# A change to a kernel

A Trainium2 kernel in Tile for eight cores. Each change is traced through the code before it is run; then its result is given, and at the end why.

## The inputs

From the reference program:

~~~python
kernel_name = 'mk_flamingo_gated_d1_seqx_r4_d23034'
~~~

The reference program's inputs, by name, type and shape, before any split over the cores:

~~~text
x: bfloat16 [32, 128, 256]
ctx_1024: bfloat16 [32, 128, 256]
g_xattn: bfloat16 [1]
g_ffn: bfloat16 [1]
L0_xattn_Wi: bfloat16 [256, 256]
L0_xattn_bi: bfloat16 [256]
L0_xattn_Wg: bfloat16 [256, 256]
L0_xattn_bg: bfloat16 [256]
L0_xattn_A: bfloat16 [256, 256]
L0_xattn_Bm: bfloat16 [256, 256]
L0_xattn_Wo: bfloat16 [256, 256]
L0_xattn_bo: bfloat16 [256]
L0_xattn_decay: bfloat16 [1, 16, 1]
L0_ffn_w_shared_in: bfloat16 [256, 512]
L0_ffn_w_shared_out: bfloat16 [256, 256]
L0_ffn_w1_shared: bfloat16 [256, 512]
L0_ffn_w2: bfloat16 [8, 256, 256]
L0_ffn_w_gate: bfloat16 [256, 8]
L0_ffn_gate_bias: bfloat16 [8]
~~~

## The kernel

This version passes the check below.

~~~python
import contextlib
import functools
import random
from concourse import mybir
import concourse.bass as bass
dt = mybir.dt
ACT = mybir.ActivationFunctionType
OP = mybir.AluOpType
AX = mybir.AxisListType
BF, F32, F16 = dt.bfloat16, dt.float32, dt.float16
NR = 4
TW = 32
SW = [8, 6, 5, 4]
OFF = [0, 1, 2, 3]
TOL = 2.0 ** -8
LAT = {("t", "s"): 197, ("t", "v"): 196, ("t", "g"): 200, ("v", "t"): 149, ("v", "g"): 155, ("v", "s"): 128,
       ("s", "t"): 174, ("s", "v"): 150, ("s", "g"): 180, ("g", "s"): 69, ("g", "v"): 70, ("g", "t"): 90,
       ("v", "v"): 127, ("g", "g"): 101, ("s", "s"): 150}
HOT = 5000
PHASE = 1640
TRIES = 60
FULL = 3
HOLD = 7
FILL = 0.8
STAG = 2600
class Plan:
    ENG = ("tensor", "scalar", "vector", "gpsimd")
    def __init__(self, nc):
        self.nc, self.ops, self.live, self.seen, self.ready, self.hold = nc, [], True, {}, {}, set()
        for e in self.ENG + ("either",):
            setattr(self, e, PlanEngine(self, e))
    @staticmethod
    def span(ap):
        size = mybir.dt.size(ap.dtype)
        pat = list(ap.ap)
        idx = [ap.offset % pat[0][0]]
        for st, n in pat[1:]:
            idx = [i + st * j for i in idx for j in (range(n) if st else (0,))]
        mask, w = 0, max(size // 2, 1)
        for i in idx:
            b = i * size // 2
            mask |= ((1 << w) - 1) << b
        return ap.tensor.name, mask
    def call(self, alts, outs, ins, whole=False, tail=0, rows=1):
        eng, fn, dur = alts[0]
        if not self.live:
            fn()
            return
        i = len(self.ops)
        deps, acc = set(self.hold), []
        t0 = 0
        for lst, wr in ((ins, False), (outs, True)):
            for ap in lst:
                nm, mask = self.span(ap)
                if wr and whole:
                    mask = (1 << 1024) - 1
                acc.append((nm, mask, wr))
                t0 = max(t0, self.ready.get(nm, 0))
        for nm, mask, wr in acc:
            for j, m2, w2 in self.seen.setdefault(nm, []):
                if j != i and (wr or w2) and mask & m2:
                    deps.add(j)
        for nm, mask, wr in acc:
            self.seen[nm].append((i, mask, wr))
        self.ops.append(dict(eng=eng, fn=fn, deps=deps, dur=dur, alts=alts, t0=t0, tail=tail, rows=rows))
    def lat(self, j, i):
        return LAT.get((self.ops[j]["eng"][0], self.ops[i]["eng"][0]), 0)
    def order(self, free, seed, eps):
        ops, n, lat = self.ops, len(self.ops), self.lat
        rnd = random.Random(seed)
        prio = [0.0] * n
        for i in reversed(range(n)):
            d = ops[i]["dur"] / (1.95 if ops[i]["eng"] == "tensor" else 1)
            prio[i] = d + rnd.random() * eps + max([ops[i]["tail"]] + [prio[k] + lat(i, k) for k in self.succ[i]])
        left = [len(o["deps"]) for o in ops]
        at = [o["t0"] for o in ops]
        pool = {e: [] for e in self.ENG}
        def add(i):
            for alt in ops[i]["alts"]:
                pool[alt[0]].append(i)
        for i in range(n):
            o = ops[i]
            o["eng"], o["fn"], o["dur"] = o["alts"][0]
            if not left[i]:
                add(i)
        free, done, start = dict(free), [], [0] * n
        while len(done) < n:
            best = None
            for e in self.ENG:
                mine = []
                for i in pool[e]:
                    alts = ops[i]["alts"]
                    ends = [max(free[x], at[i]) + d for x, _, d in alts]
                    if len(alts) == 1 or alts[ends.index(min(ends))][0] == e:
                        mine.append(i)
                if not mine:
                    continue
                now = max(free[e], min(at[i] for i in mine))
                i = max((i for i in mine if at[i] <= now), key=lambda i: (prio[i], -i))
                if best is None or now < best[0]:
                    best = (now, i, e)
            st, i, e = best
            for alt in ops[i]["alts"]:
                pool[alt[0]].remove(i)
                if alt[0] == e:
                    ops[i]["eng"], ops[i]["fn"], ops[i]["dur"] = alt
            d = ops[i]["dur"]
            if e == "tensor":
                d = d / (1.2 if st < HOT else 1.95)
            start[i] = st
            free[e] = st + d
            done.append(i)
            for k in self.succ[i]:
                at[k] = max(at[k], st + d + lat(i, k))
                left[k] -= 1
                if not left[k]:
                    add(k)
        done.sort(key=lambda i: start[i])
        return done, [(o["eng"], o["fn"], o["dur"]) for o in ops]
    def replay(self, seq, free, junk):
        ops, free = self.ops, dict(free)
        end, fills = [0] * len(ops), {}
        rate, cols, tick = [1.2, 1.2], [0, 1700], 8192 / 2.4
        def run(st, n, rows):
            k = int((st - PHASE) // tick) + 1
            while len(rate) <= k:
                hot = cols[-1] >= 3060
                rate.append((2.4 if rate[-1] == 1.2 else 1.95) if hot else 1.2)
                cols.append(0)
            cols[k] += n * rows
            return st + n / rate[k]
        for i in seq:
            o = ops[i]
            e = o["eng"]
            r = max([o["t0"]] + [end[j] + self.lat(j, i) for j in o["deps"]])
            if e == "tensor":
                t = free[e]
                for _ in range(junk.get(i, 0)):
                    t = run(t, 128, 1)
                st = max(t, r)
                n = int((r - free[e] - 40) * FILL / (128 / rate[min(len(rate) - 1, int((st - PHASE) // tick) + 1)]))
                if n > 0:
                    fills[i] = min(n, 60)
                end[i] = run(st, o["dur"], o["rows"])
            else:
                end[i] = max(free[e], r) + o["dur"]
            free[e] = end[i]
        return max(end[i] + o["tail"] for i, o in enumerate(ops)), fills
    def issue(self, free, fill):
        self.succ = [[] for _ in self.ops]
        for i, o in enumerate(self.ops):
            for j in o["deps"]:
                self.succ[j].append(i)
        best = None
        for seed in range(TRIES):
            seq, where = self.order(free, seed, 0 if seed == 0 else 100 * (1 + seed % 8))
            junk = {}
            for _ in range(4):
                cost, more = self.replay(seq, free, junk)
                if best is None or cost < best[0]:
                    best = (cost, seq, junk, where)
                junk = more
        for i in best[1]:
            if i in best[2]:
                fill(best[2][i])
            best[3][i][1]()
        self.live = False
def duration(eng, meth, a, k, outs, ins, aps, ptr):
    cols = max(x.free_size() for x in outs + ins) if eng != "tensor" else aps[2].free_size()
    psum = any(x.space == bass.MemoryType.PSUM for x in ins)
    half = all(mybir.dt.size(x.dtype) == 2 for x in outs[:1] + ins) and not psum
    if eng == "tensor":
        dur = cols * (4 if aps[1].dtype == F32 else 1)
    elif eng == "scalar":
        dur = (51 if psum else 93) + 93 * min(ptr, 1) + 0.833 * cols
    elif eng == "vector":
        per = 0.52 if half or (meth in ("tensor_scalar", "tensor_copy") and not psum) else 1.04
        if meth == "tensor_scalar" and all(mybir.dt.size(x.dtype) == 2 for x in (outs + ins)[:2]):
            per = 0.52
        if "scan" in meth:
            per = 2.08
        if meth in ("tensor_reduce", "bn_stats"):
            per = 1.04
        dur = 67 + per * cols + (63 * ptr if meth != "tensor_reduce" and cols > 1 else 0)
    elif OP.pow in a:
        dur = 505
    else:
        dur = {"tensor_scalar": 170, "tensor_tensor": 140, "tensor_copy": 115}.get(meth, 100) + 2.2 * cols
    return dur
class PlanEngine:
    def __init__(self, plan, eng):
        self.plan, self.eng = plan, eng
    def __getattr__(self, meth):
        plan, eng = self.plan, self.eng
        def op(*a, **k):
            aps = [x for x in list(a) + list(k.values()) if isinstance(x, bass.AP)]
            outs = [aps[0]] + ([k["accum_out"]] if "accum_out" in k else [])
            ins = [x for x in aps[1:] if not any(x is o for o in outs)]
            whole, rows = False, 1
            ptr = sum(1 for x in ins if x.free_size() == 1)
            if meth == "matmul":
                whole = k.get("start", False)
            elif meth == "transpose":
                whole = True
            alts = []
            for e in ("vector", "gpsimd") if eng == "either" else (eng,):
                alts.append((e, functools.partial(getattr(getattr(plan.nc, e), meth), *a, **k),
                             duration(e, meth, a, k, outs, ins, aps, ptr)))
            if meth == "matmul":
                rows = aps[1].shape[0] / 128
            plan.call(alts, outs, ins, whole, rows=rows)
        return op
def input_shard_spec():
    b8 = (("core_a", "core_b", "hbm"), None, None)
    return {"x": b8, "ctx_1024": b8}
def kernel(tc, ins, outs):
    nc = tc.nc
    out = outs[0]
    with contextlib.ExitStack() as es:
        cp = es.enter_context(tc.tile_pool(name="cp", bufs=1))
        psz = es.enter_context(tc.tile_pool(name="psz", bufs=1, space=bass.MemoryType.PSUM))
        R = Plan(nc)
        tiles = {}
        def tl(name, shape, dtype=F32):
            if name not in tiles:
                tiles[name] = cp.tile(shape, dtype, name=name)
            return tiles[name]
        Z = [psz.tile([128, 512], F32, name=f"Z{c}") for c in range(NR)]
        T = [psz.tile([128, 512], F32, name=f"T{i}") for i in range(4)]
        def bank(t, shape, dtype=F32, at=0):
            n = 1
            for d in shape:
                n *= d
            v = (t[:] if dtype is F32 else t[:].bitcast(dtype))[:, at:at + n]
            if len(shape) == 1:
                return v
            names = "abc"[:len(shape)]
            return v.rearrange(f"p ({' '.join(names)}) -> p {' '.join(names)}",
                               **dict(zip(names[1:], shape[1:])))
        x_d, c_d = ins["x"], ins["ctx_1024"]
        xt = [cp.tile([128, 256], BF, name=f"xt{c}") for c in range(NR)]
        ct = [cp.tile([128, 256], BF, name=f"ct{c}") for c in range(NR)]
        wn = {k: cp.tile([128, 2, 256], BF, name="n" + k) for k in ("Wi", "Wg", "A", "Bm", "Wo")}
        wsi = cp.tile([128, 2, 512], BF, name="wsi")
        w1 = cp.tile([128, 2, 512], BF, name="w1")
        wso = cp.tile([128, 2, 256], BF, name="wso")
        w2 = cp.tile([128, 2, 8, 256], BF, name="w2")
        wgt = cp.tile([128, 2, 8], BF, name="wgt")
        wgh = cp.tile([128, 2, 8], BF, name="wgh")
        bias = cp.tile([128, 256], BF, name="bias")
        bo = cp.tile([1, 256], BF, name="bo")
        bos = cp.tile([128, 256], F16, name="bos")
        gbias = cp.tile([1, 8], BF, name="gbias")
        gbh = cp.tile([128, 8], BF, name="gbh")
        dec = cp.tile([128, 2], BF, name="dec")
        bgc = cp.tile([128, 2], BF, name="bgc")
        bgh = cp.tile([128, 2], F32, name="bgh")
        g2 = cp.tile([128, 2], BF, name="g2")
        idf = cp.tile([128, 128], F32, name="idf")
        idb = cp.tile([128, 128], BF, name="idb")
        idh = cp.tile([128, 128], F16, name="idh")
        zw = cp.tile([128, 512], BF, name="zw")
        onesh = cp.tile([128, 128], F16, name="onesh")
        iot = cp.tile([128, 2, 8], dt.uint32, name="iot")
        act0 = cp.tile([128, 1], F32, name="act0")
        mhalf = cp.tile([128, 1], F32, name="mhalf")
        ms = contextlib.ExitStack()
        ms.enter_context(tc.manual_schedule())
        nc.vector.memset(act0[:], 0.0)
        nc.gpsimd.memset(bias[:], 0.0)
        nc.vector.memset(idf[:], 0.0)
        nc.gpsimd.affine_select(out=idf[:], in_=idf[:], compare_op=OP.not_equal, fill=1.0, base=0,
                                pattern=[[-1, 128]], channel_multiplier=1)
        nc.vector.memset(zw[:], 0.0)
        nc.vector.tensor_copy(idb[:], idf[:])
        nc.vector.tensor_copy(idh[:], idf[:])
        junk = cp.tile([128, 1], F32, name="junk")
        tg = cp.tile([128, 2], F32, name="tg")
        onesq = cp.tile([128, 128], BF, name="onesq")
        def load_tok(eng, dst, src, c):
            eng.dma_start(out=dst[:], in_=src[:, TW * c:TW * (c + 1), :].rearrange("b t d -> t b d"))
        def load_w(eng, dst, key, n):
            eng.dma_start(out=dst[:], in_=ins[key][:, :].rearrange("(k p) n -> p k n", p=128))
        load_w(nc.scalar, wn["Wi"], "L0_xattn_Wi", 256)
        load_w(nc.scalar, wn["Wg"], "L0_xattn_Wg", 256)
        nc.scalar.activation(junk[:], act0[:], ACT.Silu)
        for c in range(2):
            load_tok(nc.sync, ct[c], c_d, c)
            load_tok(nc.sync, xt[c], x_d, c)
        load_w(nc.sync, wn["Bm"], "L0_xattn_Bm", 256)
        load_w(nc.sync, wn["A"], "L0_xattn_A", 256)
        for c in range(2, NR):
            load_tok(nc.sync, ct[c], c_d, c)
            load_tok(nc.sync, xt[c], x_d, c)
        dsrc = ins["L0_xattn_decay"]
        for k in range(2):
            nc.gpsimd.dma_start(
                out=dec[:, k:k + 1],
                in_=dsrc[0, 8 * k:8 * k + 8, 0:1].unsqueeze(1).broadcast_to([8, 16, 1]))
        nc.gpsimd.dma_start(out=bias[0:1, :], in_=ins["L0_xattn_bi"][:].unsqueeze(0))
        nc.gpsimd.dma_start(out=bgc[:], in_=ins["L0_xattn_bg"][:].rearrange("(k p) -> p k", p=128))
        nc.gpsimd.memset(mhalf[:], -0.5)
        nc.gpsimd.memset(onesh[:], 1.0)
        load_w(nc.sync, wn["Wo"], "L0_xattn_Wo", 256)
        nc.sync.dma_start(out=g2[:, 0:1], in_=ins["g_xattn"][:].unsqueeze(0).broadcast_to([128, 1]))
        nc.sync.dma_start(out=g2[:, 1:2], in_=ins["g_ffn"][:].unsqueeze(0).broadcast_to([128, 1]))
        nc.sync.dma_start(out=gbias[0:1, :], in_=ins["L0_ffn_gate_bias"][:].unsqueeze(0))
        load_w(nc.sync, wgt, "L0_ffn_w_gate", 8)
        nc.sync.dma_start(out=bo[0:1, :], in_=ins["L0_xattn_bo"][:].unsqueeze(0))
        load_w(nc.sync, wsi, "L0_ffn_w_shared_in", 512)
        load_w(nc.sync, w1, "L0_ffn_w1_shared", 512)
        load_w(nc.sync, wso, "L0_ffn_w_shared_out", 256)
        for k in range(2):
            nc.sync.dma_start(
                out=w2[:, k, :, :],
                in_=ins["L0_ffn_w2"][:, 128 * k:128 * k + 128, :].rearrange("e p c -> p e c"))
        nc.vector.memset(onesq[:], 1.0)
        nc.gpsimd.memset(bos[:], 0.0)
        nc.gpsimd.memset(gbh[:], 0.0)
        nc.gpsimd.iota(iot[:], pattern=[[0, 2], [1, 8]], base=0, channel_multiplier=0)
        def warm(n, cols=512):
            for _ in range(n):
                nc.tensor.matmul(T[3][:, 0:cols], zw[:, 0:128], zw[:, 0:cols], start=True, stop=True)
        warm(6)
        for t, at in [(ct[0], 3050), (xt[0], 3150), (wn["Wi"], 4300), (wn["Wg"], 3800), (ct[1], 4300), (xt[1], 4800),
                      (wn["Bm"], 5200), (wn["A"], 5600), (ct[2], 6100), (xt[2], 6700), (ct[3], 7200), (xt[3], 7800),
                      (dec, 4500), (bias, 5500), (bgc, 6000), (wn["Wo"], 8200), (g2, 9000), (gbias, 9500),
                      (wgt, 10000), (wsi, 10500), (w1, 11000), (wso, 12000), (w2, 15000)]:
            R.ready[t[:].tensor.name] = at
        TT = {}
        def make_wt(key, dty, scale, eng, t):
            p = bank(t, (2, 256), BF)
            for ec in range(2):
                for dc in range(2):
                    R.tensor.transpose(p[:, dc, 128 * ec:128 * ec + 128],
                                       wn[key][:, ec, 128 * dc:128 * dc + 128], idb[:])
            t = TT[key] = tl("T" + key, [128, 2, 256], dty)
            if eng is R.scalar:
                R.scalar.activation(t[:], p, ACT.Copy, scale=scale)
            else:
                R.vector.tensor_scalar(t[:], p, scale, None, OP.mult)
        G = tl("G", [128, 2, 512], F16)
        du = tl("du", [128, 2, 512], F16)
        uu = [tl(f"uu{i}", [128, 2, 128 * FULL], F16) for i in range(2)]
        ds = tl("ds", [128, 2, 512], F16)
        sw = [tl(f"sw{i}", [128, 2, 512], F16) for i in range(2)]
        sf = tl("sf", [128, 2, 512], F16)
        rprev = [None]
        def layernorm_stats(src, nm):
            st = tl("bst" + nm, [128, 6], F32)
            R.vector.bn_stats(st[:], src)
            mv = tl("bmv" + nm, [128, 2], F32)
            R.vector.bn_aggr(mv[:], st[:])
            rs = tl("brs" + nm, [128, 1], F32)
            R.gpsimd.tensor_scalar(rs[:], mv[:, 1:2], 1e-5, None, OP.add)
            R.gpsimd.tensor_tensor(rs[:], rs[:], mhalf[:], OP.pow)
            return mv, rs
        decf = tl("decf", [128, 2], F32)
        Da = tl("Da", [128, 2, 4, TW], F32)
        def head(c):
            w = slice(128 * c, 128 * c + 128)
            def t32(nm, dty=F32):
                return tl(f"{nm}{c}", [128, 2, 128], dty)
            kv = tl(f"kv{c}", [128, 2, 4, TW], F32)
            r = tl(f"r{c}", [128, 2, 4, TW], F32)
            pc = bank(Z[c], (2, 128), BF)
            for k in range(2):
                R.tensor.transpose(pc[:, k, :], ct[c][:, 128 * k:128 * k + 128], idb[:])
            yield
            for k in range(2):
                R.scalar.activation(kv[:, k, :, :].rearrange("p b t -> p t b"),
                                     pc[:, k, :].rearrange("p (t b) -> p t b", b=4), ACT.Square)
            mv, rs = layernorm_stats(xt[c][:], f"q{c}")
            if c == 0:
                R.vector.tensor_copy(decf[:], dec[:])
                for k in range(2):
                    R.vector.tensor_copy(Da[:, k, :, :].rearrange("p b t -> p (b t)"),
                                          decf[:, k:k + 1].broadcast_to([128, 4 * TW]))
                R.vector.memset(Da[:, :, :, 0:1], 0.0)
            yield
            if c > 0:
                for k in range(2):
                    R.vector.scalar_tensor_tensor(
                        kv[:, k, :, 0:1], rprev[0][:, k, :, TW - 1:TW], decf[:, k:k + 1],
                        kv[:, k, :, 0:1], OP.mult, OP.add)
            R.vector.tensor_tensor_scan(r[:].rearrange("p k b t -> p (k b t)"),
                                         Da[:].rearrange("p k b t -> p (k b t)"),
                                         kv[:].rearrange("p k b t -> p (k b t)"), 0.0, OP.mult, OP.add)
            rprev[0] = r
            q = tl(f"q{c}", [128, 256], F32)
            if c % 2 == 0:
                R.vector.tensor_scalar(q[:], xt[c][:], mv[:, 0:1], rs[:], OP.subtract, OP.mult)
            else:
                nb = tl(f"nb{c}", [128, 1], F32)
                R.gpsimd.tensor_scalar(nb[:], mv[:, 0:1], rs[:], -1.0, OP.mult, OP.mult)
                R.scalar.activation(q[:], xt[c][:], ACT.Identity, bias=nb[:], scale=rs[:])
            pq = bank(Z[c], (2, 128))
            for k in range(2):
                R.tensor.transpose(pq[:, k, :], q[:, 128 * k:128 * k + 128], idf[:])
            yield
            ret, rh, rl = t32("ret"), t32("rh", BF), t32("rl", BF)
            for k in range(2):
                R.vector.tensor_tensor(ret[:, k, :].rearrange("p (t b) -> p t b", b=4),
                                        pq[:, k, :].rearrange("p (t b) -> p t b", b=4),
                                        r[:, k, :, :].rearrange("p b t -> p t b"), OP.mult)
            R.scalar.copy(rh[:], ret[:])
            pin, pg = (bank(T[c % 3], (2, 128), F32, 256 * i) for i in range(2))
            def mm(ps, X, W, start=False, stop=False):
                for k in range(2):
                    for m in range(2):
                        R.tensor.matmul(ps[:, m, :], TT[W][:, k, 128 * m:128 * m + 128], X[:, k, :],
                                         start=start and k == 0 and m == 0, stop=stop and k == 1,
                                         skip_group_check=True)
            for m in range(2):
                R.tensor.matmul(pin[:, m, :], bias[:, 128 * m:128 * m + 128], onesq[:],
                                 start=(m == 0), stop=False, skip_group_check=True)
            mm(pin, rh, "Wi")
            R.either.tensor_tensor(rl[:], ret[:], rh[:], OP.subtract)
            mm(pin, rl, "Wi", stop=True)
            yield
            ih, il = t32("ih", BF), t32("il", BF)
            R.scalar.copy(ih[:], pin)
            R.vector.tensor_tensor(il[:], pin, ih[:], OP.subtract)
            mm(pg, ih, "Wg", start=True)
            mm(pg, il, "Wg", stop=True)
            def zadd(X, W, start=False):
                for k in range(2):
                    for m in range(2):
                        R.tensor.matmul(z[c][m], TT[W][:, k, 128 * m:128 * m + 128], X[:, k, :],
                                         start=start and k == 0 and m == 0, stop=True,
                                         skip_group_check=True)
            zadd(ih, "Bm", True)
            zadd(il, "Bm")
            yield
            th, cc, ch, cl = t32("th"), t32("cc"), t32("ch", BF), t32("cl", BF)
            for m in range(2):
                R.scalar.activation(th[:, m, :], pg[:, m, :], ACT.Tanh, bias=bgh[:, m:m + 1], scale=0.5)
            R.vector.scalar_tensor_tensor(cc[:], th[:], 1.0, pin, OP.subtract, OP.mult, reverse0=True)
            R.scalar.copy(ch[:], cc[:])
            R.either.tensor_scalar(G[:, :, w], th[:], 1.0, None, OP.add)
            R.either.tensor_tensor(cl[:], cc[:], ch[:], OP.subtract)
            zadd(ch, "A")
            zadd(cl, "A")
            yield
            b0 = 128 * c
            u = uu[OFF[c] % 2] if c < FULL else du
            for m in range(2) if c == 0 else (slice(0, 2),):
                R.scalar.activation(sw[0][:, m, w], z[0][m] if c == 0 else zt(c), ACT.Tanh)
                R.vector.tensor_tensor(u[:, m, b0 + 4:b0 + 128], G[:, m, b0 + 4:b0 + 128],
                                       sw[0][:, m, b0:b0 + 124], OP.mult)
            yield
        def join(c):
            b0 = 128 * c
            u = uu[OFF[c] % 2] if c < FULL else du
            R.vector.tensor_tensor(u[:, :, b0:b0 + 4], G[:, :, b0:b0 + 4], sw[cur[c - 1] % 2][:, :, b0 - 4:b0], OP.mult)
        def zt(c):
            return bank(Z[c], (2, 128))
        z = [[zt(c)[:, m, :] for m in range(2)] for c in range(NR)]
        badm = tl("badm", [128, NR + 3], F32)
        R.gpsimd.memset(badm[:], 0.0)
        sbd = tl("sbd", [128, 2, 16], F16)
        cur = [0] * NR
        def sweep(c, final, bnd, j):
            cur[c] += 1
            i = cur[c]
            b0, b1 = 128 * c, 128 * c + 128
            a = 4 * i if c == 0 else 0
            lo = b0 + a
            if final and c > 0:
                R.gpsimd.tensor_copy(sbd[:, :, 4 * c:4 * c + 4], sw[cur[c - 1] % 2][:, :, b0 - 4:b0])
            old, new = sw[(i - 1) % 2], sw[i % 2]
            if c < FULL:
                parts = [("nA", uu[j % 2])] if i > 1 else []
                parts.append(("A", uu[(j - 1) % 2]))
            else:
                parts = [("A", du)]
            for W, u in parts:
                for k in range(2):
                    for m in range(2):
                        R.tensor.matmul(z[c][m][:, a:128], TT[W][:, k, 128 * m:128 * m + 128], u[:, k, lo:b1],
                                        start=False, stop=True, skip_group_check=True)
            if final:
                if c == 0:
                    for m in range(2):
                        R.scalar.activation(sf[:, m, b0:b1], z[c][m], ACT.Tanh)
                else:
                    R.scalar.activation(sf[:, :, b0:b1], zt(c), ACT.Tanh)
                return
            hi = b1 + 4 if bnd else b1
            if c < FULL:
                u = uu[j % 2]
                h2 = hi if c + 1 < FULL else b1
                for m in range(2) if c == 0 else (slice(0, 2),):
                    R.scalar.activation(new[:, m, lo:b1], z[c][m][:, a:128] if c == 0 else zt(c), ACT.Tanh)
                    R.vector.tensor_tensor(u[:, m, lo + 4:h2], G[:, m, lo + 4:h2], new[:, m, lo:h2 - 4], OP.mult)
                if bnd and c + 1 == FULL:
                    e = slice(b1 - 4, b1)
                    R.vector.tensor_tensor(ds[:, :, e], new[:, :, e], old[:, :, e], OP.subtract)
                    R.vector.tensor_tensor(du[:, :, b1:b1 + 4], G[:, :, b1:b1 + 4], ds[:, :, e], OP.mult)
            else:
                R.scalar.activation(new[:, :, lo:b1], zt(c), ACT.Tanh)
                R.vector.tensor_tensor(ds[:, :, lo:b1], new[:, :, lo:b1], old[:, :, lo:b1], OP.subtract)
                R.vector.tensor_tensor(du[:, :, lo + 4:hi], G[:, :, lo + 4:hi], ds[:, :, lo:hi - 4], OP.mult)
        def check(c):
            a = 128 * c + (4 * cur[0] if c == 0 else 0)
            w = slice(a, 128 * c + 128)
            R.either.tensor_tensor(ds[:, :, w], sf[:, :, w], sw[(cur[c] - 1) % 2][:, :, w], OP.subtract)
            R.vector.tensor_reduce(badm[:, c:c + 1], ds[:, :, w], AX.XY, OP.max, apply_absolute_value=True)
            if c > 0:
                b = slice(4 * c, 4 * c + 4)
                R.gpsimd.tensor_tensor(sbd[:, :, b], sf[:, :, 128 * c - 4:128 * c], sbd[:, :, b], OP.subtract)
                R.vector.tensor_reduce(badm[:, c + 3:c + 4], sbd[:, :, b], AX.XY, OP.max, apply_absolute_value=True)
        nbk = [0]
        def nb_():
            nbk[0] += 1
            return Z[-nbk[0] % 4]
        ev = [cp.tile([128, 8, 256], BF, name=f"ev{c}") for c in range(NR)]
        bade = cp.tile([128, 8, 1], F32, name="bade")
        coll = [None]
        @contextlib.contextmanager
        def exchanges(n):
            with tc.collective(replica_groups=[list(range(8))],
                               shared_outs=[e[:] for e in ev] + [bade[:]] * (n - NR), sems=n) as cc:
                coll[0] = cc
                yield
        def tail(c):
            w = slice(128 * c, 128 * c + 128)
            py = bank(T[c], (256,))
            R.tensor.matmul(py, idb[:], xt[c][:], start=True, stop=False, skip_group_check=True)
            R.tensor.matmul(py, onesh[:], bos[:], start=False, stop=False, skip_group_check=True)
            for k in range(2):
                R.tensor.matmul(py, sf[:, k, w], TT["Wo"][:, k, :], start=False, stop=(k == 1),
                                 skip_group_check=True)
            mv, rs = layernorm_stats(py, f"h{c}")
            yield
            h = tl(f"h{c % 2}_", [128, 256], F16)
            R.vector.tensor_scalar(h[:], py, mv[:, 0:1], rs[:], OP.subtract, OP.mult)
            tb = nb_()
            ph = bank(tb, (2, 128), F16)
            for k in range(2):
                R.tensor.transpose(ph[:, k, :], h[:, 128 * k:128 * k + 128], idh[:])
            hT = tl(f"hT{c % 2}_", [128, 2, 128], F16)
            R.scalar.copy(hT[:], ph)
            yield
            pl = bank(tb, (8,), F32, 256)
            R.tensor.matmul(pl, onesq[:], gbh[:], start=True, stop=False)
            for k in range(2):
                R.tensor.matmul(pl, hT[:, k, :], wgh[:, k, :], start=False, stop=(k == 1))
            top = tl(f"top{c % 2}_", [128, 8], F32)
            R.vector.max(top[:], pl)
            idx = tl(f"idx{c % 2}_", [128, 8], dt.uint32)
            R.vector.max_index(idx[:], top[:], pl)
            tt = tl(f"tt{c % 2}_", [128, 8], F32)
            R.scalar.activation(tt[:], pl, ACT.Tanh, bias=top[:, 0:1], scale=-1.0)
            def inproj(W):
                pj = bank(nb_(), (4, 128))
                for f in range(4):
                    for k in range(2):
                        R.tensor.matmul(pj[:, f, :], W[:, k, 128 * f:128 * f + 128], hT[:, k, :],
                                         start=(k == 0), stop=(k == 1))
                sa = tl(f"sa{c % 2}_", [128, 2, 128], F32)
                R.scalar.activation(sa[:], pj[:, 0:2, :], ACT.Silu)
                return pj, sa
            def hidden(pj, sa, j):
                hd = tl(f"hd{j}_{c % 2}", [128, 2, 128], BF)
                R.vector.scalar_tensor_tensor(hd[:], sa[:], tg[:, 1:2], pj[:, 2:4, :], OP.mult, OP.mult)
                return hd
            p1 = inproj(w1)
            eq = tl(f"eq{c % 2}_", [128, 2, 8], F32)
            R.vector.tensor_tensor(eq[:], iot[:], idx[:, 0:2].unsqueeze(2).broadcast_to([128, 2, 8]), OP.is_equal)
            mk = tl(f"mk{c % 2}_", [128, 8], F32)
            R.vector.tensor_tensor(mk[:], eq[:, 0, :], eq[:, 1, :], OP.add)
            yield
            t1 = tl(f"t1{c % 2}_", [128, 8], F32)
            R.vector.tensor_scalar(t1[:], tt[:], 1.0, None, OP.add)
            R.vector.reciprocal(t1[:], t1[:])
            ex = tl(f"ex{c % 2}_", [128, 8], F32)
            sm = tl(f"sm{c % 2}_", [128, 1], F32)
            R.vector.scalar_tensor_tensor(ex[:], tt[:], 1.0, t1[:], OP.subtract, OP.mult, accum_out=sm[:])
            rsm = tl(f"rsm{c % 2}_", [128, 1], F32)
            R.vector.reciprocal(rsm[:], sm[:])
            we = tl(f"we{c % 2}_", [128, 8], BF)
            R.vector.scalar_tensor_tensor(we[:], ex[:], rsm[:], mk[:], OP.mult, OP.mult)
            h1 = hidden(*p1, 1)
            p0 = inproj(wsi)
            yield
            h0 = hidden(*p0, 0)
            wb = tl(f"wb{c % 2}_", [128, 8, 128], BF)
            for hf in range(2):
                pb = bank(nb_(), (4, 128))
                for e in range(4):
                    R.tensor.matmul(pb[:, e, :], we[:, 4 * hf + e:4 * hf + e + 1].broadcast_to([128, 128]),
                                     idb[:], start=True, stop=True)
                R.scalar.copy(wb[:, 4 * hf:4 * hf + 4, :], pb)
            yield
            hw = tl(f"hw{c % 2}_", [128, 2, 8, 128], BF)
            for k in range(2):
                R.tensor.matmul(py, h0[:, k, :], wso[:, k, :], start=False, stop=False,
                                 skip_group_check=True)
            for hf in range(2):
                e0 = 4 * hf
                for k in range(2):
                    R.vector.tensor_tensor(hw[:, k, e0:e0 + 4, :], wb[:, e0:e0 + 4, :],
                                            h1[:, k, :].unsqueeze(1).broadcast_to([128, 4, 128]), OP.mult)
                    for e in range(e0, e0 + 4):
                        R.tensor.matmul(py, hw[:, k, e, :], w2[:, k, e, :], start=False,
                                         stop=(e == 7 and k == 1), skip_group_check=True)
            yield
            o = tl(f"o{c}", [128, 256], BF)
            R.scalar.copy(o[:], py)
            every = ev[c]
            def exchange():
                cc = coll[0]
                cc.remote_dma_broadcast_einops(every[:], o[:], remote_sem=cc.sems[c], repeat="R p f -> S p R f")
                cc.wait_inc(cc.sems[c], 16, acquire=[every[:]])
                for b in range(4):
                    eng = (nc.scalar, nc.sync, nc.gpsimd, nc.sync)[b] if c == 0 else nc.gpsimd if c == 1 and b == 3 else nc.sync
                    eng.dma_start(
                        out=out[:, TW * c:TW * c + TW, :].rearrange("(r b) t d -> b t r d", b=4)[b],
                        in_=every[:].rearrange("(t b) r d -> b t r d", b=4)[b])
            R.call([("gpsimd", exchange, 100)], [], [o[:]], tail=(0, 3600, 6200, 8800)[c])
        def run(g, n=1):
            for _ in range(n):
                next(g, None)
        hs = [head(c) for c in range(NR)]
        def weights(i):
            if i == 0:
                make_wt("Wi", BF, 1.0, R.scalar, T[0])
            if i == 1:
                make_wt("Wg", BF, 1.0, R.scalar, T[1])
                R.gpsimd.tensor_scalar(bgh[:], bgc[:], 0.5, None, OP.mult)
            if i == 2:
                make_wt("Bm", BF, 1.0, R.scalar, T[2])
                make_wt("A", BF, 0.5, R.vector, Z[3])
                TT["nA"] = tl("TnA", [128, 2, 256], BF)
                R.either.tensor_scalar(TT["nA"][:], TT["A"][:], -1.0, None, OP.mult)
            if i == 5:
                R.scalar.activation(tg[:], g2[:], ACT.Tanh)
                R.vector.tensor_scalar(bos[0:1, :], bo[:], tg[0:1, 0:1], None, OP.mult)
                R.vector.tensor_scalar(wgh[:], wgt[:], 0.5, None, OP.mult)
                R.vector.tensor_scalar(gbh[0:1, :], gbias[:], 0.5, None, OP.mult)
            if i == 6:
                make_wt("Wo", F16, tg[:, 0:1], R.vector, T[3])
        def round_(j):
            for c in reversed(range(NR)):
                i = j - OFF[c]
                if i == 1 and c > 0:
                    join(c)
                if 1 <= i <= SW[c]:
                    up = j - OFF[c + 1] if c + 1 < NR else 0
                    sweep(c, i == SW[c], 0 < up < SW[c + 1] if c + 1 < NR else False, j)
                else:
                    assert i <= SW[c] or c + 1 == NR or j - OFF[c + 1] >= SW[c + 1]
        for i in range(7 + NR - 1):
            for c in range(NR):
                if c <= i:
                    run(hs[c])
                if c == 0:
                    weights(i)
            if i >= 7:
                round_(i - 6)
        for j in range(NR, max(SW[c] + OFF[c] for c in range(NR)) + 1):
            round_(j)
        def all_tails(then={}):
            tails = [tail(c) for c in range(NR)]
            order = [3, 2, 1, 0]
            for i in range(7 + 2 * 3):
                for j, c in enumerate(order):
                    if i >= 2 * j:
                        run(tails[c])
                if i in then:
                    then[i]()
        bad1 = tl("bad1", [128, 1], F32)
        badb = tl("badb", [128, 1], BF)
        badf = tl("badf", [128, 1], F32)
        badi = tl("badi", [128, 1], dt.int32)
        def make_flag():
            R.vector.tensor_reduce(bad1[:], badm[:], AX.X, OP.max)
            R.vector.tensor_scalar(badb[:], bad1[:], TOL, None, OP.is_gt)
            pbad = bank(nb_(), (1,))
            R.tensor.matmul(pbad, onesq[:], badb[:], start=True, stop=True)
            R.vector.tensor_copy(badf[:], pbad)
            def gather():
                cc = coll[0]
                cc.remote_dma_broadcast_einops(bade[:], badf[:], remote_sem=cc.sems[NR], repeat="R p f -> S p R f")
                cc.wait_inc(cc.sems[NR], 16, acquire=[bade[:]])
            R.call([("gpsimd", gather, 100)], [], [badf[:]])
        def fill(n):
            for _ in range(n):
                nc.tensor.matmul(T[3][:, 256:384], zw[:, 0:128], zw[:, 0:128], start=False, stop=True,
                                 skip_group_check=True)
        def checks():
            R.hold = {len(R.ops) - 1}
            for c in reversed(range(NR)):
                check(c)
            make_flag()
            R.hold = set()
        all_tails({HOLD: checks})
        ex = contextlib.ExitStack()
        ex.enter_context(exchanges(NR + 1))
        R.issue(dict(tensor=2400, scalar=3200, vector=2000, gpsimd=4600), fill)
        ex.close()
        ms.close()
        nc.vector.tensor_reduce(bad1[:], bade[:].rearrange("p r f -> p (r f)"), AX.X, OP.max)
        nc.vector.tensor_copy(badi[:], bad1[:])
        anybad = nc.values_load(badi[0:1, 0:1], min_val=0, max_val=128)
        with tc.If(anybad > 0):
            for c in range(NR):
                run(head(c), 20)
            pf = tl("pf", [128, 2, 512], F32)
            zs = tl("zs", [128, 2, 512], F32)
            for c in range(NR):
                for m in range(2):
                    R.vector.tensor_copy(pf[:, m, 128 * c:128 * c + 128], z[c][m])
            R.vector.memset(du[:], 0.0)
            with tc.For_i(0, 128):
                for m in range(2):
                    zz = T[m]
                    for k in range(2):
                        R.tensor.matmul(zz[:], TT["A"][:, k, 128 * m:128 * m + 128], du[:, k, :],
                                         start=(k == 0), stop=(k == 1))
                    R.vector.tensor_tensor(zs[:, m, :], pf[:, m, :], zz[:], OP.add)
                R.scalar.activation(sf[:], zs[:], ACT.Tanh)
                R.vector.tensor_tensor(du[:, :, 4:512], G[:, :, 4:512], sf[:, :, 0:508], OP.mult)
            with exchanges(NR):
                all_tails()
~~~

## The check

Each version is built for the chip and then run in the instruction-level simulator with its race detector on. The run must end, and the outputs must be finite and agree with the reference within bounds. A version can fail by a data race, a semaphore race, a deadlock, NaN or inf, wrong values, a read of memory that it has not written, or a refusal by the build. The simulator fills memory that was never written with NaN and refuses most reads of bytes that still belong to an earlier tile. Tile gives a tile its slot at its first write; tiles of one tag take their slots in the order in which the code first writes them, while other ready work may be reordered; a deadlock over slots is found when the kernel is built.

## Change 1, to the kernel above

~~~diff
--- before.py
+++ after.py
@@ -352,8 +352,7 @@
             mv = tl("bmv" + nm, [128, 2], F32)
             R.vector.bn_aggr(mv[:], st[:])
             rs = tl("brs" + nm, [128, 1], F32)
-            R.gpsimd.tensor_scalar(rs[:], mv[:, 1:2], 1e-5, None, OP.add)
-            R.gpsimd.tensor_tensor(rs[:], rs[:], mhalf[:], OP.pow)
+            R.gpsimd.tensor_scalar(rs[:], mv[:, 1:2], 1e-5, -0.5, OP.add, OP.pow)
             return mv, rs
         decf = tl("decf", [128, 2], F32)
         Da = tl("Da", [128, 2, 4, TW], F32)
@@ -607,7 +606,8 @@
                                          stop=(e == 7 and k == 1), skip_group_check=True)
             yield
             o = tl(f"o{c}", [128, 256], BF)
-            R.scalar.copy(o[:], py)
+            R.scalar.copy(o[:, 0:128], py[:, 0:128])
+            R.vector.tensor_copy(o[:, 128:256], py[:, 128:256])
             every = ev[c]
             def exchange():
                 cc = coll[0]
~~~

### Trace

1. Hunk 1, `layernorm_stats`: two GpSimd ops on `rs` ([128,1] F32, SBUF) become one `tensor_scalar` with immediates 1e-5 and -0.5, ops add then pow; `mhalf` loses its reader. Hunk 2, the end of `tail(c)`: one ScalarE copy of `py` (256 F32 columns at the start of bank `T[c]`) into `o` ([128,256] BF) becomes a ScalarE copy of columns 0:128 and a VectorE copy of 128:256. No tag, semaphore or shape changes.

2. Hunk 1, value. Before: rs = var + 1e-5, then rs = rs ^ mhalf, with `nc.gpsimd.memset(mhalf[:], -0.5)`. After: (var + 1e-5) ^ -0.5. The argument order matches a form already used: `tensor_scalar(nb[:], mv[:, 0:1], rs[:], -1.0, OP.mult, OP.mult)` gives out, in, scalar1, scalar2, op0, op1. The operand order of pow must be data to the power of scalar; the unfused `tensor_tensor(rs, rs, mhalf, pow)` had data first, and `OP.subtract` in `q` (xt minus mean) shows the same order for tensor_scalar. Variance is nonnegative, so the base is at least 1e-5 and no NaN arises. Value is the same.

3. Hunk 1, legality. Input `mv` and output `rs` are SBUF F32, as GpSimd needs; `mv` is a tile from `cp`, not PSUM, even when `src` is `py`, because `bn_stats` on VectorE reads that. GpSimd already runs pow as a tensor_tensor op. Whether pow is accepted as the second op of a GpSimd tensor_scalar is not stated by the Trainium skill; the printed lines contain no refusal, and `duration` tests `OP.pow in a` without naming a method.

4. Hunk 1, planner. `aps` = [rs, mv], outs = [rs], ins = [mv slice]; `OP.pow in a` holds, so dur is 505. The dependency on `bn_aggr` comes from the mask of `mv[:,1:2]`. Readers of `rs` (the `q` scalar, `nb`, `h`) depend on this one write. The removed middle op took with it only an rs-to-rs dependency. `mhalf` stays written and unread, which harms nothing.

5. Hunk 2, bytes. `o` columns 0:128 and 128:256 together cover all 256; `py` is `bank(T[c], (256,))`, a 2-D view, so `py[:, 128:256]` is bytes 512 to 1024 per partition of one 2 KiB bank. VectorE reads PSUM F32 and writes SBUF BF, a legal cast; ScalarE likewise. `exchange` declares `[o[:]]`, whose mask meets both halves, so the planner places it after both writers, and Tile traces the two writes before the remote DMA that reads `o[:]`.

6. Do the two copies collide on bank `T[c]`? The planner sees two reads and adds no edge, so neither waits on the other there. The Trainium skill's PSUM page says a ScalarE read and a VectorE read of one bank and quadrant at once raise a collision, disjoint columns included. Synchronisation, however, is generated by Tile beneath the planner: it serializes any same-bank pair of two engines within a tensor, and both views are of the one tile `T[c]`. The code already leans on this: `R.vector.max_index(idx[:], top[:], pl)` and the ScalarE `activation(tt[:], pl, ..., bias=top[:, 0:1])` both follow `max` and both read `pl` with no data edge between them. The tile-wide bank dependency closes the question.

7. Could the serialization make a cycle? `manual_schedule` fixes an issue order; each wait points to an earlier issued instruction, so none points forward. TensorE `fill` matmuls write `T[3][:, 256:384]`; next to tail 3's copies they fall under the same bank dependency, and their columns are outside `py`.

8. Different op counts and times can make `issue` select another order. `order` releases an op only when `left[k]` is zero, so it stays topological. All eight cores run the same program, so their exchange order agrees. `checks` sets `R.hold = {len(R.ops) - 1}` at i = 7: tail 3 ended at i = 6, tail 0 runs its second segment last at i = 7, so the held op is still its `hT` copy.

9. Fallback branch: `R.live` is False, so calls go directly; names `o{c}`, `brs...` already exist. The new VectorE copy still runs before `exchange`, under Tile's dependencies.

10. Forecast: it should pass. The riskiest new access is VectorE reading `py[:, 128:256]` beside ScalarE on bank `T[c]`, closed by Tile's same-bank ordering on one tile. The residue is a refusal of pow in the fused GpSimd op, which no printed line supports.

Verdict before the run: it passes the check (chance of passing: 86 in 100).

### Result

The version was refused by the build.

~~~text
AssertionError: tensor_scalar on nc.gpsimd: op0=add and op1=pow must each be one of bypass, add, subtract, mult, max, min, is_equal, is_gt, is_ge, is_le, is_lt, the Pool engine's TENSOR_SCALAR op set (neuron-cc: NCC_IXCG966 "Instruction engine check failed (Pool)"; a bit-vector op pair is a Vector-engine-only form there, NCC_IBIR766). not_equal and the bit-vector ops run on nc.vector.tensor_scalar; divide, pow, mod and abs_max on neither engine's tensor_scalar
~~~

## Trying a fix

The build refuses a `tensor_scalar` on `nc.gpsimd` with op0=add and op1=pow: pow is not in the Pool engine's op set for that instruction, and the message adds that neither engine's `tensor_scalar` takes pow. Only one printed line makes this pair, the fused `R.gpsimd.tensor_scalar(rs[:], mv[:, 1:2], 1e-5, -0.5, OP.add, OP.pow)` in `layernorm_stats`, set by hunk 1; steps 3 and 10 left its legality open. The other Pool `tensor_scalar` lines use add and mult, which are listed. The repair has to supply the power through another instruction. Moving the fused form to VectorE would be refused too. The two-op form, add by `tensor_scalar` and pow by `tensor_tensor` against `mhalf`, is what passed before, and `mhalf` is still allocated and set to -0.5. So the fused line itself is the fault and goes; the split evacuation of `py` stays.

~~~diff
--- before.py
+++ after.py
@@ -353,5 +353,6 @@
             R.vector.bn_aggr(mv[:], st[:])
             rs = tl("brs" + nm, [128, 1], F32)
-            R.gpsimd.tensor_scalar(rs[:], mv[:, 1:2], 1e-5, -0.5, OP.add, OP.pow)
+            R.gpsimd.tensor_scalar(rs[:], mv[:, 1:2], 1e-5, None, OP.add)
+            R.gpsimd.tensor_tensor(rs[:], rs[:], mhalf[:], OP.pow)
             return mv, rs
         decf = tl("decf", [128, 2], F32)
~~~

The restored pair was accepted by the build in the passing version, so the refusal should go. What remains new is the split copy of `py` into `o`, which the refusal may have hidden. Its two halves cover all 256 columns, `exchange` reads `o[:]` after both, and same-bank accesses of `T[c]` by two engines are serialized by Tile. The planner may pick another order, but a topological one. The risk left is that changed order under the manual schedule. Chance of passing: 90 in 100.

The patched version passed the check.

The run confirms that the refusal is gone and that the split copy of `py` passes the check beside the restored pair; the patched version was not run on a chip. The patch cures the fault for the check and adds no order beyond the passing kernel's. It gives up the fusion, so hunk 1 is taken back whole and only hunk 2 remains of the change.

## Why change 1 failed

The deciding rule comes from the build's message: each op of a `tensor_scalar` has to be in the op set that the engine running it has for `tensor_scalar`. Before the change the power went through `tensor_tensor`, with the exponent in the tile `mhalf`, and that form passed the build. `R.gpsimd` only records a `functools.partial`, which `issue` calls later, so the refusal likely falls there.

On a chip. The build refuses this version, so no program exists and nothing reaches a chip.

The trace in hindsight. Step 3 went wrong. It saw the exact question, whether pow is accepted as the second op of a GpSimd `tensor_scalar`, and closed it with "the printed lines contain no refusal". It took support from GpSimd's `tensor_tensor` with `OP.pow`, but that shows only that one instruction form accepts the op. Step 10 then kept the refusal as a small residue.

The printed code gave a hint. The passing kernel keeps a whole `mhalf` tile, filled by `nc.gpsimd.memset(mhalf[:], -0.5)`, and spends two GpSimd instructions, although it fuses two ops with an immediate in `nb`. That layout suggests, without proving it, that pow was available only in the tensor form.

Step 3 also leaned on `duration` testing `OP.pow in a` without naming a method. That test, which step 4 uses rightly, sets a planner cost and says nothing on legality. The trace's finding on hunk 2 agrees with the patched version, which keeps both copies of `py` and passes.

To carry over. When a change puts an op into another instruction form, by fusing two instructions or otherwise, check each op against the op set of that form on that engine: `pow` in GpSimd `tensor_tensor` does not make it legal in `tensor_scalar`. A constant tile kept only to feed the tensor form is a sign to look.
